# A change to a kernel

A Trainium2 kernel in raw Bass. Each change is traced through the code before it is run; then its result is given, and at the end why.

## The inputs

From the reference program:

~~~python
kernel_name = 'mk_seq_preln_d1_jaxref_r4_f90dc3'
~~~

The reference program's inputs, by name, type and shape:

~~~text
L0_attn_x: float32 [4, 1024, 256]
L0_attn_time_maa_k: float32 [1, 1, 256]
L0_attn_time_maa_v: float32 [1, 1, 256]
L0_attn_time_maa_r: float32 [1, 1, 256]
L0_attn_time_maa_g: float32 [1, 1, 256]
L0_attn_time_decay: float32 [16, 1]
L0_attn_time_faaaa: float32 [16, 1]
L0_attn_Wr: float32 [256, 256]
L0_attn_Wk: float32 [256, 256]
L0_attn_Wv: float32 [256, 256]
L0_attn_Wg: float32 [256, 256]
L0_attn_Wo: float32 [256, 256]
L0_attn_ln_w: float32 [256]
L0_attn_ln_b: float32 [256]
L0_ffn_gate_w: float32 [8, 256]
L0_ffn_w1: float32 [8, 256, 896]
L0_ffn_w2: float32 [8, 896, 256]
L0_ffn_w3: float32 [8, 256, 896]
~~~

## The kernel

This version passes the check below. Parts that the changes do not touch are left out, as marked.

~~~python
from contextlib import ExitStack
import numpy as np
import concourse.bass as bass
from concourse import mybir
F32 = mybir.dt.float32
F32R = mybir.dt.float32r
I32 = mybir.dt.int32
U32 = mybir.dt.uint32
ALU = mybir.AluOpType
ACT = mybir.ActivationFunctionType
AX_X = mybir.AxisListType.X
P = 128
B, T, C = 4, 1024, 256
NTOK = B * T
H = 16
N = C // H
KT = C // P
Q = P
TPS = 2
W = TPS * Q
STEPS = NTOK // W
SPB = T // W
HG = 4
NG = H // HG
GPS = TPS * NG
HPB = H // KT
LN_EPS = 1e-5
GN_EPS = 1e-5 * 64
E = 8
F = 896
FT = F // P
CAP = T * 2 // E * 5 // 4
SLOTS = B * CAP
ST = SLOTS // P
ROW = C + E + 1
DROP = 1.0e6
WP = 4
NW = KT * F
WPC = NW // WP
RING = 4
CHUNKS = [(0, 2), (2, 4), (6, 4)]
NCH = len(CHUNKS)
LAM_MIN, LAM_MAX, FAR = 1.0e-30, 1.0e3, -1.0e34
REST = CHUNKS[0][1]
COMMON = ST - REST
class At:
    alone = {}
    def __init__(self, const, reg=None, least=0):
        self.const, self.reg, self.least = const, reg, least
    def __sub__(self, k):
        return At(self.const - k, self.reg, self.least)
    def __add__(self, k):
        return At(self.const + k, self.reg, self.least)
    def count(self, per=1, more=0):
        v = per * self.const + more
        return v if self.reg is None else self.reg * per + v
    def wait(self, eng, sem, per=1, more=0):
        v = self.count(per, more)
        if self.reg is None:
            if v > 0:
                eng.wait_ge(sem, v)
        else:
            assert per * (self.least + self.const) + more > 0
            eng.wait_ge(sem, v)
            if eng in At.alone:
                eng.sem_inc(At.alone[eng], 1)
    def valid(self, n):
        return self.reg is not None or 0 <= self.const < n
class Chain:
    def __init__(self, eng, sem):
        self.eng, self.sem, self.n = eng, sem, 0
    def add(self, ins):
        self.n += 1
        ins.then_inc(self.sem, 1)
    def sync(self):
        self.eng.wait_ge(self.sem, self.n)
    def link(self, ins):
        self.add(ins)
        self.sync()
    def reset(self):
        if self.n:
            self.sync()
            self.eng.sem_inc(self.sem, -self.n)
            self.n = 0
def build(nc, x, maa, decay_row, decay_ch, u_row, wrT, wkT, wvT, wgT, woT, lnw, lnb, gateT, w1, w2, w3, out):
    disp = nc.dram_tensor("disp", [E * SLOTS, ROW], F32).ap()
    persist = ExitStack()
    with persist:
        def tensors(ctx):
            def sb(name, shape, dt=F32):
                return ctx.enter_context(nc.sbuf_tensor(name, shape, dt))
            def ps(name, shape):
                return ctx.enter_context(nc.psum_tensor(name, shape, F32))
            return sb, ps
        sems = {}
        def sem(name):
            if name not in sems:
                sems[name] = persist.enter_context(nc.semaphore(name))
            return sems[name]
        At.alone = {nc.sync: sem("sp_waited"), nc.gpsimd: sem("pool_waited")}
        sb, _ = tensors(persist)
        whi = [[sb(f"whi0_{m}", [P, NW], F32R) for m in range(3)]]
# ... lines 103 to 114 left out
def expert_views(w1, w3, w2):
    return [w1.rearrange("e (k p) f -> e p k f", p=P), w3.rearrange("e (k p) f -> e p k f", p=P),
            w2.rearrange("e (j p) c -> e p j c", p=P) if w2 is not None else None]
def phase_a(nc, sb, ps, ctx, sem, ident, x, maa, decay_row, decay_ch, u_row, weights, lnw, lnb, gateT, disp, out,
            whi, wlo, wraw, first_w, taken):
    x_ring = sb("x_ring", [P, RING, TPS, C])
    per = KT * C
    staged = [wraw[1][:, k * per:(k + 1) * per].rearrange("p (k c) -> p k c", k=KT) for k in range(NW // per)]
    w_in_sb = [*staged, *[sb(f"w_in_sb{k}", [P, KT, C])[:] for k in range(len(staged), 5)]]
    WV, WO = w_in_sb[2], w_in_sb[4]
# ... lines 125 to 156 left out
    EH = ST // 2
# ... lines 158 to 185 left out
    shift2 = sb("shift2", [P, TPS])
    z = sb("z", [P, KT, W])
    zg = sb("zg", [P, KT, W])
    x1 = [sb(f"x1_{k}", [P, TPS, C]) for k in range(2)]
# ... lines 190 to 192 left out
    rstd2 = sb("rstd2", [P, TPS])
    row = [sb(f"row{k}", [P, TPS, ROW]) for k in range(2)]
# ... lines 195 to 205 left out
    before = [sb(f"before{r}", [P, TPS + 1, E]) for r in range(2)]
    over = sb("over", [P, TPS, E])
# ... lines 208 to 219 left out
    SB = 3
    p_score = [pS[0][:], pS[1][:], pK[:, :].rearrange("p (h i) -> p h i", h=HG)]
    p_sums = pX[:, 0, 0:TPS * H].rearrange("p (t h) -> p t h", t=TPS)
    pO_tok = pO[:, :].rearrange("p (t c) -> p t c", t=TPS)
# ... lines 224 to 233 left out
    empty_out = sem("empty_out")
# ... lines 235 to 246 left out
    z_ready, zg_ready, wo_done = sem("z_ready"), sem("zg_ready"), sem("wo_done")
    x1_ready, x1_out, stat2_ready, rstd2_ready = sem("x1_ready"), sem("x1_out"), sem("stat2_ready"), sem("rstd2_ready")
    xn2_ready, x2t_done, x2T_ready = sem("xn2_ready"), sem("x2t_done"), sem("x2T_ready")
    logit_done, lsub_ready, lexp_ready, took_ready = sem("logit_done"), sem("lsub_ready"), sem("lexp_ready"), sem("took_ready")
    count_done, slot_ready, sent = sem("count_done"), sem("slot_ready"), [sem(f"sent{k}") for k in range(2)]
# ... lines 252 to 255 left out
    NCONST, NLATE = 1 + 4, 1 + 4
    x_view = x.rearrange("(s t p) c -> s p t c", t=TPS, p=P)
    out_view = out[0:NTOK, :].rearrange("(s t p) c -> s p t c", t=TPS, p=P)
    def walk(eng, step, before={}):
        for s in range(-1, SPB):
            if s in before:
                before[s]()
            step(At(s))
        with eng.Fori(SPB, STEPS - SPB + 1, SPB) as s0:
            for j in range(SPB):
                step(At(j, s0, SPB))
        for s in range(STEPS, STEPS + 3):
            if s in before:
                before[s]()
            step(At(s))
    with nc.Block() as block:
        @block.sync
        def _(sp):
# ... lines 274 to 281 left out
            def clear_table(half):
                sp.wait_ge(set_pool, 4)
                for e in range(half * E // 2, (half + 1) * E // 2):
                    for h in range(2):
                        first = e * SLOTS + h * EH * P
                        sp.dma_start(disp[first:first + EH * P, :].rearrange("(p t) c -> p (t c)", p=P),
                                     empty.rearrange("p t c -> p (t c)")).then_inc(empty_out, 16)
            def step(s):
                front, post = s, s - 2
                if post.valid(STEPS):
                    post.wait(sp, x1_ready, 1, 1)
                    post.wait(sp, x1_out, 16)
                    q = post.count()
                    dst = out_view[q] if post.reg is None else out_view[bass.ds(q, 1)].rearrange("o p t c -> p (o t) c")
                    sp.dma_start(dst, x1[post.const % 2][:]).then_inc(x1_out, 16)
                    new = post + RING
                    if new.valid(STEPS):
                        q = new.count()
                        src = x_view[q] if new.reg is None else x_view[bass.ds(q, 1)].rearrange("o p t c -> p (o t) c")
                        sp.dma_start(x_ring[:, new.const % RING], src).then_inc(x_in, 16)
                if front.valid(STEPS):
                    front.wait(sp, rT_ready, 1, 1)
                    front.wait(sp, att_done, GPS)
                    if front.const == 0 and front.reg is None:
                        sp.wait_ge(set_pool, 2)
                    for h in range(HPB):
                        sp.dma_start(r_heads[h * N:(h + 1) * N, :, h, :], rT[h * N:(h + 1) * N, :, :]).then_inc(heads_ready, 16)
            def first_weights():
                sp.wait_ge(empty_out, 16 * 2 * E)
                for m in range(2):
                    sp.dma_start(wraw[m][:].rearrange("p (k f) -> p k f", k=KT),
                                 expert_views(*first_w, None)[m][0]).then_inc(w_in[m], 16)
# ... lines 314 to 317 left out
        def _(pool):
# ... lines 319 to 339 left out
                chain.sync()
                bd = blockdiag[:].rearrange("p (g n) -> p g n", n=N)
                chain.link(nc.gpsimd.affine_select(out=bd, in_=bd, compare_op=ALU.is_ge, fill=0.0,
                                                   base=0, pattern=[[-N, P // N], [0, N]], channel_multiplier=1))
                chain.link(nc.gpsimd.affine_select(out=bd, in_=bd, compare_op=ALU.is_ge, fill=0.0,
                                                   base=N - 1, pattern=[[N, P // N], [0, N]], channel_multiplier=-1))
                chain.reset()
                nc.gpsimd.engine_nop().then_inc(set_pool, 1)
            def empty_rows():
                chain.link(nc.gpsimd.memset(empty, 0.0))
                chain.link(nc.gpsimd.tensor_copy(empty[:, :, ROW - 1].bitcast(I32), empty_i[:]))
                chain.reset()
                nc.gpsimd.engine_nop().then_inc(set_pool, 1)
            def scatter(send):
                send.wait(pool, slot_ready, 1, 1)
                if send.reg is None and send.const == 0:
                    pool.wait_ge(empty_out, 16 * 2 * E)
                pool.wait_ge(set_pool, 1)
                for k in range(2):
                    for t in range(TPS):
                        nc.gpsimd.indirect_dma_start(
                            disp, bass.IndirectOffsetOnAxis(ap=slot_i[send.const % 2][:, k, t:t + 1], axis=0),
                            row[send.const % 2][:, t, :], None,
                            bounds_check=E * SLOTS - 1, oob_is_err=False).then_inc(sent[send.const % 2], 16)
            def step(s):
                nxt, front, post, send = s + 1, s, s - 2, s - 3
                if post.valid(STEPS):
                    post.wait(pool, wo_done)
                    post.wait(pool, z_ready, 1, 1)
                    nc.gpsimd.tensor_tensor(zg[:], z[:], gT[post.const % 2][:], ALU.mult).then_inc(zg_ready, 1)
                if s.reg is None and s.const == STEPS + 1:
                    scatter(send - 1)
                first = s.reg is None and s.const == 0
                def norm():
                    nxt.wait(pool, stat1_ready, 1, 1)
                    pool.wait_ge(set_pool, 1)
                    chain.add(nc.gpsimd.tensor_scalar(nmean1[:], mv1[:, :, 0], -1.0, None, ALU.mult))
                    chain.link(nc.gpsimd.tensor_scalar(var1[:], mv1[:, :, 1], LN_EPS, None, ALU.add))
                    nxt.wait(pool, xn_ready)
                    chain.link(nc.gpsimd.tensor_tensor(rstd1[:], var1[:], mhalf[:, 0:TPS], ALU.pow))
                    nc.gpsimd.tensor_tensor(shift1[:], nmean1[:], rstd1[:], ALU.mult).then_inc(rstd1_ready, 1)
                if nxt.valid(STEPS) and not first:
                    norm()
                if front.valid(STEPS):
                    front.wait(pool, diff_ready, 1, 1)
                    front.wait(pool, mix_ready[3])
# ... lines 386 to 395 left out
                    chain.add(nc.gpsimd.tensor_scalar(nmean2[:], mv2[:, :, 0], -1.0, None, ALU.mult))
                    chain.link(nc.gpsimd.tensor_scalar(var2[:], mv2[:, :, 1], LN_EPS, None, ALU.add))
                    post.wait(pool, xn2_ready)
                    chain.link(nc.gpsimd.tensor_tensor(rstd2[:], var2[:], mhalf[:, 0:TPS], ALU.pow))
                    nc.gpsimd.tensor_tensor(shift2[:], nmean2[:], rstd2[:], ALU.mult).then_inc(rstd2_ready, 1)
                if front.valid(STEPS):
                    front.wait(pool, hi_ready[3], 1, 1)
                    nc.gpsimd.tensor_tensor(mix_lo[3][:], mixt[:], mix_hi[3][:].bitcast(F32), ALU.subtract).then_inc(mix_ready[3], 1)
                    front.wait(pool, intra_done, GPS)
                    front.wait(pool, rT_ready, 1, 1)
                    if first:
                        pool.wait_ge(set_act, 2)
                    nc.gpsimd.tensor_tensor(
                        r_dec[:].rearrange("p k (t i) -> p k t i", i=Q), rT[:].rearrange("p k (t i) -> p k t i", i=Q),
                        rdecay[:].unsqueeze(2).to_broadcast([P, KT, TPS, Q]), ALU.mult).then_inc(rdec_ready, 1)
                if send.valid(STEPS) and s.const != STEPS:
                    scatter(send)
                if s.reg is None and s.const in (STEPS, STEPS + 1):
                    m = s.const - STEPS
                    for q in range(WP):
                        cut = slice(q * WPC, (q + 1) * WPC)
                        pool.wait_ge(whi_ready, WP * m + q + 1)
                        nc.gpsimd.tensor_tensor(wlo[m][:, cut], wraw[m][:, cut], whi[m][:, cut].bitcast(F32),
                                                ALU.subtract).then_inc(wlo_ready, 1)
                chain.reset()
            walk(pool, step, {0: tables, 1: empty_rows})
            for k in range(2):
                pool.wait_ge(sent[k], 16 * TPS * STEPS)
        @block.scalar
        def _(act):
            for dst, src in ((lam_row, decay_row), (lam_ch, decay_ch)):
                nc.scalar.dma_start(dst[:], src).then_inc(decay_in, 16)
            act.wait_ge(decay_in, 32)
            nc.scalar.activation(lam_row[:], lam_row[:], ACT.Exp)
            nc.scalar.activation(lam_ch[:], lam_ch[:], ACT.Exp).then_inc(set_act, 1)
            def decay_tables():
                act.wait_ge(set_dve, 1)
                nc.scalar.activation(dmask[:], dmask[:], ACT.Exp)
                for k in range(KT):
                    nc.scalar.activation(rdecay[:, k, :], colf[:], ACT.Exp, scale=lam_ch[:, k:k + 1])
                nc.scalar.activation(kdecay[:], lam_row[:], ACT.Exp, scale=rest[:, 0:1])
                nc.scalar.activation(sdecay[:], lam_ch[:], ACT.Exp, scale=-float(Q)).then_inc(set_act, 1)
            def weights_high(ks):
                act.wait_ge(const_in, 16 * NCONST)
                for k in ks:
                    if k == 2:
                        act.wait_ge(set_dve, 2)
                    nc.scalar.copy(w_hi[k][:], w_in_sb[k]).then_inc(w_hi_ready, 1)
            def step(s):
                nxt, front, att, post, send = s + 1, s, s - 1, s - 2, s - 3
                first = s.reg is None and s.const == 0
                def norm():
                    nxt.wait(act, rstd1_ready, 1, 1)
                    nxt.wait(act, xt_done)
                    xa = x_ring[:, nxt.const % RING]
                    for t in range(TPS):
                        ins = nc.scalar.activation(xn[:, t, :], xa[:, t, :], ACT.Identity,
                                                   scale=rstd1[:, t:t + 1], bias=shift1[:, t:t + 1])
                    ins.then_inc(xn_ready, 1)
                def mixing_hi(front, k):
                    front.wait(act, mixed_ready[k], 1, 1)
                    front.wait(act, proj_done[k])
                    nc.scalar.copy(mix_hi[k][:], mixt[:] if k == 3 else mixed[k % 2][:]).then_inc(hi_ready[k], 1)
                if front.valid(STEPS):
                    front.wait(act, xt_done, 1, 1)
                    front.wait(act, mixed_ready[2])
                    front.wait(act, mixed_ready[3])
                    nc.scalar.copy(xT[front.const % 2][:, :, 1:], pX[:]).then_inc(xT_ready, 1)
                    if first:
                        weights_high(range(2, 4))
                if send.valid(STEPS):
                    send.wait(act, lsub_ready, 1, 1)
                    nc.scalar.activation(lexp[:], lsub[:], ACT.Exp).then_inc(lexp_ready, 1)
                if nxt.valid(STEPS) and not first:
                    norm()
                if front.valid(STEPS):
                    for k in (0, 1, 3):
                        if k == 3 and first:
                            decay_tables()
                        mixing_hi(front, k)
                if att.valid(STEPS):
                    att.wait(act, intra_done, GPS, GPS)
                    att.wait(act, ssum_done)
                    nc.scalar.activation(ysq[:], pY[:], ACT.Square).then_inc(ysq_ready, 1)
                if post.valid(STEPS):
                    post.wait(act, rstd2_ready, 1, 1)
                    post.wait(act, sent[post.const % 2], 16 * TPS, -16 * TPS * (post.const % 2))
                    post.wait(act, x2t_done, 1, -1)
                    for t in range(TPS):
                        ins = nc.scalar.activation(row[post.const % 2][:, t, 0:C], x1[post.const % 2][:, t, :], ACT.Identity,
                                                   scale=rstd2[:, t:t + 1], bias=shift2[:, t:t + 1])
                    ins.then_inc(xn2_ready, 1)
                if att.valid(STEPS):
                    att.wait(act, z_ready)
                    nc.scalar.copy(yn[:], pY[:]).then_inc(y_ready, 1)
                if front.valid(STEPS):
                    mixing_hi(front, 2)
                if front.valid(STEPS):
                    front.wait(act, proj_done[0], 1, 1)
                    front.wait(act, heads_ready, 16 * HPB)
                    front.wait(act, rdec_ready)
                    nc.scalar.copy(rT[:], pA[:]).then_inc(rT_ready, 1)
                    if first:
                        norm()
                if att.valid(STEPS):
                    att.wait(act, gvar_ready, 1, 1)
                    att.wait(act, spread_done)
                    nc.scalar.activation(grstd[:].rearrange("p t (h n) -> p (t h) n", n=N),
                                         gvar[:].unsqueeze(2).to_broadcast([P, TPS * H, N]), ACT.Sqrt).then_inc(grstd_ready, 1)
                if front.valid(STEPS):
                    front.wait(act, proj_done[1], 1, 1)
                    front.wait(act, att_done, GPS)
                    nc.scalar.copy(kT[:], pB[:]).then_inc(kT_ready, 1)
                if post.valid(STEPS):
                    post.wait(act, x2t_done, 1, 1)
                    post.wait(act, logit_done)
                    nc.scalar.copy(x2T[:], pO_ch).then_inc(x2T_ready, 1)
                if front.valid(STEPS):
                    front.wait(act, proj_done[2], 1, 1)
                    front.wait(act, intra_done, GPS)
                    nc.scalar.copy(v_pad[:, :, :, 0:4:3, :].rearrange("p t m a n -> p (t m) a n"),
                                   pA_tok.rearrange("p t (m a n) -> p (t m) a n", a=2, n=N)).then_inc(v_ready, 1)
                    front.wait(act, proj_done[3], 1, 1)
                    front.wait(act, zg_ready, 1, -1)
                    nc.scalar.activation(gT[front.const % 2][:], pB[:], ACT.Gelu).then_inc(gT_ready, 1)
                if att.valid(STEPS):
                    att.wait(act, yn_ready, 1, 1)
                    act.wait_ge(late_in, 16 * NLATE)
                    att.wait(act, zg_ready)
                    for k in range(KT):
                        ins = nc.scalar.activation(z[:, k, :], yn[:, k, :], ACT.Identity,
                                                   scale=lnw_sb[:, k:k + 1], bias=lnb_sb[:, k:k + 1])
                    ins.then_inc(z_ready, 1)
            def first_high():
                for m in range(2):
                    act.wait_ge(w_in[m], 16)
                    for q in range(WP):
                        cut = slice(q * WPC, (q + 1) * WPC)
                        nc.scalar.copy(whi[m][:, cut], wraw[m][:, cut]).then_inc(whi_ready, 1)
            walk(act, step, {0: lambda: weights_high(range(2)), STEPS: first_high})
        @block.vector
        def _(dve):
# ... lines 538 to 546 left out
            def decay_logs():
                dve.wait_ge(set_act, 1)
                for lam in (lam_ch, lam_row):
                    chain.add(nc.vector.tensor_scalar(lam[:], lam[:], LAM_MAX, LAM_MIN, ALU.min, ALU.max))
                chain.sync()
                nc.vector.tensor_tensor(dmask[:], lam_row[:].unsqueeze(2).to_broadcast([P, H, Q]),
                                        lag[:].unsqueeze(1).to_broadcast([P, H, Q]), ALU.mult).then_inc(set_dve, 1)
            def weights_low(ks):
                for k in ks:
                    dve.wait_ge(w_hi_ready, k + 1)
                    nc.vector.tensor_tensor(w_lo[k][:], w_in_sb[k], w_hi[k][:].bitcast(F32), ALU.subtract).then_inc(w_lo_ready, 1)
            def center_v():
                dve.wait_ge(const_in, 16 * NCONST)
                wv4 = WV.rearrange("p k (h n) -> p (k h) n", n=N)
                chain.link(nc.vector.reduce_sum(vmean[:], wv4, axis=AX_X))
                chain.link(nc.vector.tensor_scalar(vmean[:], vmean[:], 1.0 / N, None, ALU.mult))
                nc.vector.tensor_tensor(wv4, wv4, vmean[:].unsqueeze(2).to_broadcast([P, KT * H, N]), ALU.subtract).then_inc(set_dve, 1)
                weights_low([0])
                chain.reset()
            def before_first():
                decay_logs()
                center_v()
            def slot_tables():
                dve.wait_ge(set_pool, 3)
                chain.add(nc.vector.tensor_copy(iota_e[:], iota_i[:]))
                chain.add(nc.vector.tensor_copy(base[:], base_i[:]))
                chain.link(nc.vector.tensor_copy(base0[:], base_i[:]))
            def bonus(half):
                dve.wait_ge(late_in, 16 * NLATE)
                dve.wait_ge(set_act, 2)
                for h in range(half * H // 2, (half + 1) * H // 2):
                    ins = nc.vector.scalar_tensor_tensor(dmask[:, h, :], ident[:], u_sb[:, h:h + 1], dmask[:, h, :],
                                                         ALU.mult, ALU.add)
                chain.link(ins)
            def ln_stats(src, stats, mv):
                for t in range(TPS):
                    chain.add(nc.vector.bn_stats(stats[:, t, :], src[:, t, :]))
                chain.sync()
            def mixing(s, k):
                if k == 2:
                    s.wait(dve, mix_ready[0], 1, 1)
                else:
                    s.wait(dve, mix_ready[2 if k == 0 else 1])
                for c in range(KT):
                    ins = nc.vector.scalar_tensor_tensor(mixed[k % 2][:, c, :], diff[:, c, :], maa_sb[:, k, c:c + 1],
                                                         xT[s.const % 2][:, c, 1:], ALU.mult, ALU.add)
                ins.then_inc(mixed_ready[k], 1)
            def mixing_lo(s, k):
                s.wait(dve, hi_ready[k], 1, 1)
                nc.vector.tensor_tensor(mix_lo[k][:], mixed[k % 2][:], mix_hi[k][:].bitcast(F32), ALU.subtract).then_inc(mix_ready[k], 1)
            def step(s):
# ... lines 598 to 612 left out
                def mask_scores(g):
                    att.wait(dve, att_done, GPS, g + 1)
                    att.wait(dve, intra_done, GPS, g - 3)
                    q = g % NG
                    nc.vector.tensor_tensor(attm[g % 4][:], p_score[g % SB], dmask[:, q * HG:(q + 1) * HG, :],
                                            ALU.mult).then_inc(attm_ready, 1)
# ... lines 619 to 720 left out
                if o:
                    post.wait(dve, wo_done, 1, 1)
                    post.wait(dve, x1_out, 16, -16)
                    post.wait(dve, xn2_ready)
                    src = x_ring[:, post.const % RING]
                    nc.vector.tensor_tensor(x1[par_p][:], src, pO_tok, ALU.add).then_inc(x1_ready, 1)
                if a:
                    mask_scores(5)
# ... lines 729 to 745 left out
                if first:
                    norm_stats()
                if r and (a or f):
                    route()
                if first:
# ... lines 751 to 755 left out
                if a:
                    att.wait(dve, ssum_done, 1, 1)
                    att.wait(dve, grstd_ready)
                    chain.link(nc.vector.tensor_scalar(gvar[:], pX[:, 0, 0:TPS * H], 1.0 / N, GN_EPS, ALU.mult, ALU.add))
# ... lines 760 to 773 left out
                if first:
                    bonus(1)
                    slot_tables()
                if r and (a or f):
                    slots()
                chain.reset()
            walk(dve, step, {0: before_first, 2: lambda: dve.wait_ge(set_pool, 4)})
            nc.vector.tensor_tensor(taken[:], base[:], base0[:], ALU.subtract).then_inc(taken_ready, 1)
            dve.wait_ge(taken_ready, 1)
        @block.tensor
        def _(pe):
            pe.wait_ge(set_pool, 1)
            def project(s, k, dst):
                s.wait(pe, mix_ready[k], 1, 1)
                if s.reg is None and s.const == 0:
                    pe.wait_ge(w_lo_ready, k + 1)
                for m in range(KT):
                    for c in range(KT):
                        cut = slice(m * P, (m + 1) * P)
                        nc.tensor.matmul(dst[:, m, :], w_hi[k][:, c, cut], mix_hi[k][:, c, :], start=(c == 0), stop=False)
                        nc.tensor.matmul(dst[:, m, :], w_hi[k][:, c, cut], mix_lo[k][:, c, :], start=False, stop=False)
                        ins = nc.tensor.matmul(dst[:, m, :], w_lo[k][:, c, cut], mix_hi[k][:, c, :], start=False, stop=(c == KT - 1))
                ins.then_inc(proj_done[k], 1)
            def v_block(t, c):
                return v_pad[:, t, c * HPB // 2:(c + 1) * HPB // 2, 0:4:3, :]
            def group_norm(att, front):
                att.wait(pe, ysq_ready, 1, 1)
                if front.valid(STEPS):
                    front.wait(pe, xT_ready, 1, 1)
                att.wait(pe, yn_ready)
                heads = blockdiag[:].rearrange("p (h n) -> p h n", n=N)[:, :, 0]
                for t in range(TPS):
                    for k in range(KT):
                        ins = nc.tensor.matmul(p_sums[:, t, k * HPB:(k + 1) * HPB], ysq[:, k, t * Q:(t + 1) * Q], heads,
                                               start=True, stop=True)
                ins.then_inc(ssum_done, 1)
            def spread(att):
                att.wait(pe, grstd_ready, 1, 1)
                for t in range(TPS):
                    for k in range(KT):
                        ins = nc.tensor.transpose(pX[:, k, t * Q:(t + 1) * Q], grstd[:, t, k * P:(k + 1) * P], ident[:])
                ins.then_inc(spread_done, 1)
            def step(s):
                front, att, post, send = s, s - 1, s - 2, s - 3
                def count(send):
                    if send.valid(STEPS):
                        send.wait(pe, took_ready, 1, 1)
                        if att.valid(STEPS):
                            att.wait(pe, attm_ready, GPS, GPS)
                        send.wait(pe, slot_ready)
                        r = send.const % 2
                        cnt = pS[0][:, 0, 0:TPS * E]
                        nc.tensor.matmul(pS[0][:, 0, 0:(TPS + 1) * E], ones[:], before[r][:].rearrange("p t e -> p (t e)"), start=True, stop=False)
                        nc.tensor.matmul(cnt, tri[:], took[r][:].rearrange("p t e -> p (t e)"), start=False, stop=True).then_inc(count_done, 1)
                if s.reg is None and s.const == 1:
                    pe.wait_ge(late_in, 16 * NLATE)
                    pe.wait_ge(set_pool, 3)
                if not att.valid(STEPS) and not post.valid(STEPS):
                    count(send)
                if front.valid(STEPS):
                    front.wait(pe, xn_ready, 1, 1)
                    front.wait(pe, yn_ready, 1, -1)
                    front.wait(pe, xT_ready)
                    for t in range(TPS):
                        for c in range(KT):
                            ins = nc.tensor.transpose(pX[:, c, t * Q:(t + 1) * Q], xn[:, t, c * P:(c + 1) * P], ident[:])
                    ins.then_inc(xt_done, 1)
                if att.valid(STEPS):
                    att.wait(pe, kdec_ready, 1, 1)
                    att.wait(pe, v_ready, 1, 1)
                    for t in range(TPS):
                        for c in range(KT):
                            ins = nc.tensor.matmul(p_kv[:, t, c, :], k_dec[:, t, c * P:(c + 1) * P], v_block(t, c),
                                                   start=True, stop=True)
                    ins.then_inc(kv_done, 1)
                    att.wait(pe, y_ready)
                    att.wait(pe, rdec_ready, 1, 1)
                    att.wait(pe, kT_ready, 1, 1)
                    att.wait(pe, heads_ready, 16 * HPB, 16 * HPB)
                    def across(t):
                        att.wait(pe, state_ready, TPS, t)
                        for c in range(KT):
                            nc.tensor.matmul(pY[:, c, t * Q:(t + 1) * Q], state[t][:, c, :], r_dec[:, c, t * Q:(t + 1) * Q],
                                             start=(t == 0 and c == 0), stop=False, skip_group_check=True)
                    def scores(g):
                        t, q = divmod(g, NG)
                        c, h = divmod(q * HG, HPB)
                        att.wait(pe, attm_ready, GPS, g - SB + 1)
                        if g == 0 and send.valid(STEPS):
                            send.wait(pe, slot_ready)
                        if g == 1 and send.valid(STEPS):
                            send.wait(pe, lsub_ready, 1, 1)
                        nc.tensor.matmul(p_score[g % SB], kT[:, c, t * Q:(t + 1) * Q], r_heads[:, c, h:h + HG, t * Q:(t + 1) * Q],
                                         start=True, stop=True).then_inc(att_done, 1)
                    def within(g):
                        t, q = divmod(g, NG)
                        att.wait(pe, attm_ready, GPS, g + 1)
                        for h in range(HG):
                            c, pos = divmod(q * HG + h, HPB)
                            ins = nc.tensor.matmul(pY[pos // 2 * 2 * N:(pos // 2 + 1) * 2 * N, c, t * Q:(t + 1) * Q],
                                                   v_pad[:, t, (q * HG + h) // 2, pos % 2 * 2:(pos % 2 + 1) * 2, :].rearrange("p a n -> p (a n)"),
                                                   attm[g % 4][:, h, :], start=False, stop=(g == GPS - 1 and h == HG - 1), skip_group_check=True)
                        ins.then_inc(intra_done, 1)
                    LEAD = SB - 1
                    across(0)
                    for g in range(LEAD):
                        scores(g)
                    for g in range(LEAD, NG + 1):
                        scores(g)
                        within(g - LEAD)
                if post.valid(STEPS):
                    post.wait(pe, zg_ready, 1, 1)
                    post.wait(pe, x2T_ready)
                    for t in range(TPS):
                        for c in range(KT):
                            ins = nc.tensor.matmul(pO_tok[:, t, :], zg[:, c, t * Q:(t + 1) * Q], WO[:, c, :],
                                                   start=(c == 0), stop=(c == KT - 1))
                    ins.then_inc(wo_done, 1)
                    if not att.valid(STEPS):
                        count(send)
                if att.valid(STEPS):
                    across(1)
                    for g in range(NG + 1, GPS):
                        scores(g)
                        within(g - LEAD)
                    for g in range(GPS - LEAD, GPS):
                        within(g)
                if front.valid(STEPS):
                    front.wait(pe, state_ready, TPS)
                    project(front, 0, pA)
                if att.valid(STEPS):
                    group_norm(att, front)
                if front.valid(STEPS):
                    front.wait(pe, gT_ready)
                    project(front, 1, pB)
                if post.valid(STEPS):
                    post.wait(pe, xn2_ready, 1, 1)
                    for t in range(TPS):
                        for c in range(KT):
                            ins = nc.tensor.transpose(pO_ch[:, c, t * Q:(t + 1) * Q], row[post.const % 2][:, t, c * P:(c + 1) * P], ident[:])
                    ins.then_inc(x2t_done, 1)
                if front.valid(STEPS):
                    front.wait(pe, mix_ready[2], 1, 1)
                    if front.reg is None and front.const == 0:
                        pe.wait_ge(w_lo_ready, 3)
                    front.wait(pe, rT_ready, 1, 1)
                    for t in range(TPS):
                        for c in range(KT):
                            cut = slice(t * Q, (t + 1) * Q)
                            nc.tensor.matmul(pA_tok[:, t, :], mix_hi[2][:, c, cut], w_hi[2][:, c, :], start=(c == 0), stop=False)
                            nc.tensor.matmul(pA_tok[:, t, :], mix_hi[2][:, c, cut], w_lo[2][:, c, :], start=False, stop=False)
                            ins = nc.tensor.matmul(pA_tok[:, t, :], mix_lo[2][:, c, cut], w_hi[2][:, c, :], start=False, stop=(c == KT - 1))
                    ins.then_inc(proj_done[2], 1)
                if att.valid(STEPS):
                    count(send)
                    spread(att)
                if front.valid(STEPS):
                    front.wait(pe, kT_ready, 1, 1)
                    front.wait(pe, kdec_ready)
                    if att.valid(STEPS):
                        att.wait(pe, attm_ready, GPS, GPS)
                    for t in range(TPS):
                        for c in range(KT):
                            ins = nc.tensor.transpose(pK_tok[:, t, c * P:(c + 1) * P], kT[:, c, t * Q:(t + 1) * Q], ident[:])
                    ins.then_inc(kt_done, 1)
                    project(front, 3, pB)
                if post.valid(STEPS):
                    post.wait(pe, x2T_ready, 1, 1)
                    if att.valid(STEPS):
                        att.wait(pe, attm_ready, GPS, GPS)
                    for t in range(TPS):
                        for c in range(KT):
                            ins = nc.tensor.matmul(p_logit[:, t, :], x2T[:, c, t * Q:(t + 1) * Q], gate_sb[:, c, :],
                                                   start=(c == 0), stop=(c == KT - 1))
                    ins.then_inc(logit_done, 1)
            walk(pe, step)
def phase_b(nc, sb, ps, ctx, sem, ident, whi, wlo, wraw, w1, w2, w3, taken, disp, out):
    CW = max(n for _, n in CHUNKS) * P
# ... lines 952 to 960 left out
    NY = 4
# ... lines 962 to 964 left out
    py = [ps(f"py{k}", [P, 512]) for k in range(2)]
# ... lines 966 to 975 left out
    HPE = NCH * FT
    TB = 2 * NCH - 1
    rows_view = disp.rearrange("(e t p) c -> e p t c", e=E, p=P)
    w_view = expert_views(w1, w3, w2)
    def row_of(view, e):
        i = e.count()
        return view[i] if e.reg is None else view[bass.ds(i, 1)].squeeze(0)
    def pair(e):
        u = e.const % 2
        return e - u, u
    def where_taken(eng, e, tiles, work, other):
        i = e.count()
        n = eng.value_load(taken[0:1, i:i + 1] if e.reg is None else taken[0:1, bass.ds(i, 1)])
        with eng.If(n > tiles * P):
            work()
        with eng.Else():
            other()
    def pass_over(eng, e, *signals):
        for s, at, per, by in signals:
            e.wait(eng, s, per, at)
            eng.sem_inc(s, by)
    def run(eng, step):
        for e in range(2):
            step(At(e))
        with eng.Fori(2, E - 3, 2) as e0:
            for u in range(2):
                step(At(u, e0, 2))
        for e in range(E - 2, E):
            step(At(e))
    def banks():
        for c, (t0, n) in [*enumerate(CHUNKS)][1:] + [(0, CHUNKS[0])]:
            if n * P * KT <= 512:
                yield c, range(KT), range(t0, t0 + n)
            else:
                for k in range(KT):
                    yield c, range(k, k + 1), range(t0, t0 + n)
    ROW_LOADS = [CHUNKS[1], CHUNKS[2], CHUNKS[0]]
    BANKS = list(banks())
    assert len(BANKS) == TB
    LAST_BANK = [max(i for i, b in enumerate(BANKS) if b[0] == c) for c in range(NCH)]
    def bank_of(i, n):
        _, ks, ts = BANKS[i]
        w = len(ts) * P
        src = pt[n % 2][:, 0:len(ks) * w].rearrange("p (k s) -> p k s", k=len(ks))
        cut = (slice(None), slice(ks[0], ks[-1] + 1), slice(ts[0] * P, ts[0] * P + w))
        return src, cut
    def added_before(eng, e, more):
        even, u = pair(e)
        for r in range(NY):
            n = len(range(r, ST * u + more, NY))
            even.wait(eng, added[r], 16 * ST // NY, 16 * n)
# ... lines 1027 to 1029 left out
            def load_rows(e):
                e.wait(sp, turned, TB)
                e.wait(sp, rows_used, 2)
                for k, (t0, n) in enumerate(ROW_LOADS):
                    src = (t0 - REST) % ST
                    sp.dma_start(xtok[:, t0:t0 + n, :], row_of(rows_view, e)[:, src:src + n, :]).then_inc(rows_in[k], 16)
            def load_weights(e, m):
                even, u = pair(e)
                k = (3 * u + m) % 2
                e.wait(sp, wlo_ready, 3 * WP, WP * (m - 1))
                dst = wraw[k][:].rearrange("p (k f) -> p k f", k=KT if m < 2 else FT)
                sp.dma_start(dst, row_of(w_view[m], e)).then_inc(w_in[k], 16)
            load_rows(At(0))
            load_weights(At(0), 2)
            def step(e):
                nxt = e + 1
                if nxt.valid(E):
                    for m in range(2):
                        load_weights(nxt, m)
                    load_rows(nxt)
                    load_weights(nxt, 2)
# ... lines 1051 to 1053 left out
            def keep_index(e):
                for k in range(3):
                    e.wait(pool, rows_in[k], 16, 16)
                pool.wait_ge(rows_in[0], 16)
                nc.gpsimd.tensor_copy(index[e.const % 2][:], xtok[:, :, ROW - 1].bitcast(I32)).then_inc(index_ready, 1)
                e.wait(pool, index_ready, 1, 1)
                pool.sem_inc(rows_used, 1)
            def split_lo(e, m):
                u = pair(e)[1]
                k = (3 * u + m) % 2
                for q in range(WP):
                    cut = slice(q * WPC, (q + 1) * WPC)
                    e.wait(pool, whi_ready, 3 * WP, WP * m + q + 1)
                    pool.wait_ge(rows_in[0], 16)
                    nc.gpsimd.tensor_tensor(wlo[e.const % 2][m][:, cut], wraw[k][:, cut], whi[e.const % 2][m][:, cut].bitcast(F32),
                                            ALU.subtract).then_inc(wlo_ready, 1)
# ... lines 1070 to 1078 left out
                def add(t):
                    j = ST * u + t
                    e.wait(pool, ysb_ready, ST, t + 1)
                    pool.wait_ge(rows_in[0], 16)
                    nc.gpsimd.indirect_dma_start(
                        out, bass.IndirectOffsetOnAxis(ap=index[e.const % 2][:, t:t + 1], axis=0),
                        ysb[j % NY][:], None, compute_op=ALU.add).then_inc(added[j % NY], 16)
# ... lines 1086 to 1093 left out
            def split_hi(e, m, q):
                even, u = pair(e)
                cut = slice(q * WPC, (q + 1) * WPC)
                even.wait(act, w_in[(3 * u + m) % 2], 24, 16 * ((3 * u + m) // 2 + 1))
                if m < 2:
                    e.wait(act, h_done, HPE, -HPE)
                else:
                    e.wait(act, ffn_done, ST, -ST)
                nc.scalar.copy(whi[e.const % 2][m][:, cut], wraw[(3 * u + m) % 2][:, cut]).then_inc(whi_ready, 1)
            def turn_hi(e, i):
                u = e.const % 2
                src, cut = bank_of(i, TB * u + i)
                e.wait(act, turned, TB, i + 1)
                nc.scalar.copy(xh[cut], src).then_inc(xh_ready, 1)
            def gate(e, c, f):
                k = (pair(e)[1] * HPE + c * FT + f) % 2
                w = CHUNKS[c][1] * P
                e.wait(act, h_done, HPE, c * FT + f + 1)
                e.wait(act, hid_ready, HPE, c * FT + f - 1)
                nc.scalar.activation(gated[k][:, 0:w], p1[k][:, 0:w], ACT.Silu).then_inc(gated_ready, 1)
            def hidden_hi(e, c, f):
                u = pair(e)[1]
                k = (u * HPE + c * FT + f) % 2
                w = CHUNKS[c][1] * P
                e.wait(act, hid_ready, HPE, c * FT + f + 1)
                if f == 0:
                    free_hidden(act, e, c)
                nc.scalar.copy(hh[(u * NCH + c) % 2][:, f, 0:w], hid[k][:, 0:w]).then_inc(hh_ready, 1)
            def scale_out(e, t):
                j = ST * pair(e)[1] + t
                even, u = pair(e)
                e.wait(act, ffn_done, ST, t + 1)
                e.wait(act, weight_ready, 1, 1)
                if e.reg is not None or ST * e.const + t >= NY:
                    even.wait(act, added[j % NY], 16 * ST // NY, 16 * (j // NY))
                nc.scalar.activation(ysb[j % NY][:], py[j % 2][:, 0:C], ACT.Copy, scale=weight[e.const % 2][:, t:t + 1]).then_inc(ysb_ready, 1)
            def hidden(e, c, pieces):
                for f in range(FT):
                    gate(e, c, f)
                    if f:
                        hidden_hi(e, c, f - 1)
                        if pieces:
                            split_hi(e + 1, *pieces.pop(0))
                hidden_hi(e, c, FT - 1)
            def scale_chunk(e, c):
                t0, n = CHUNKS[c]
                for t in range(t0, t0 + n):
                    scale_out(e, t)
            def scale_rest(e, t):
                def work():
                    scale_out(e, t)
                    if t + 1 < REST:
                        scale_rest(e, t + 1)
                where_taken(act, e, COMMON + t, work, lambda: pass_over(act, e, (ysb_ready, t, ST, REST - t)))
# ... lines 1148 to 1156 left out
                def hidden_rest():
                    turn_hi(e, TB - 1)
                    hidden(e, 0, [])
# ... lines 1160 to 1173 left out
            def free_hidden(eng, e, c):
                n = c - 2 if c >= 2 else c - 2 + NCH
                past = e if c >= 2 else e - 1
                t0, cnt = CHUNKS[n]
                past.wait(eng, ffn_done, ST, t0 + cnt)
# ... lines 1179 to 1181 left out
            def turn_lo(e, i):
                src, cut = bank_of(i, TB * (e.const % 2) + i)
                e.wait(dve, xh_ready, TB, i + 1)
                nc.vector.tensor_tensor(xl[cut], src, xh[cut].bitcast(F32), ALU.subtract).then_inc(xl_ready, 1)
            def keep_weight(e):
                for k in range(3):
                    e.wait(dve, rows_in[k], 16, 16)
                e.wait(dve, ysb_ready, ST, -ST)
                col = e.count(1, C)
                src = xtok[:, :, col] if e.reg is None else xtok[:, :, bass.ds(col, 1)].squeeze(2)
                nc.vector.tensor_scalar(weight[e.const % 2][:], src, 1.0, None, ALU.mult).then_inc(weight_ready, 1)
                e.wait(dve, weight_ready, 1, 1)
                dve.sem_inc(rows_used, 1)
            def hidden_value(e, c, f):
                k = (pair(e)[1] * HPE + c * FT + f) % 2
                w = CHUNKS[c][1] * P
                e.wait(dve, gated_ready, HPE, c * FT + f + 1)
                e.wait(dve, hl_ready, HPE, c * FT + f - 1)
                nc.vector.tensor_tensor(hid[k][:, 0:w], gated[k][:, 0:w], p3[k][:, 0:w], ALU.mult).then_inc(hid_ready, 1)
            def hidden_lo(e, c, f):
                u = pair(e)[1]
                k = (u * HPE + c * FT + f) % 2
                w = CHUNKS[c][1] * P
                e.wait(dve, hh_ready, HPE, c * FT + f + 1)
                s = (u * NCH + c) % 2
                nc.vector.tensor_tensor(hl[s][:, f, 0:w], hid[k][:, 0:w], hh[s][:, f, 0:w].bitcast(F32),
                                        ALU.subtract).then_inc(hl_ready, 1)
            def hidden(e, c):
                for f in range(FT):
                    hidden_value(e, c, f)
                    if f:
                        hidden_lo(e, c, f - 1)
                hidden_lo(e, c, FT - 1)
# ... lines 1215 to 1222 left out
                def hidden_rest():
                    turn_lo(e, TB - 1)
                    hidden(e, 0)
# ... lines 1226 to 1236 left out
            def turn(e, i):
                n = TB * (e.const % 2) + i
                _, ks, ts = BANKS[i]
                e.wait(pe, rows_in[next(k for k, (t0, n) in enumerate(ROW_LOADS) if t0 <= ts[0] < t0 + n)], 16, 16)
                e.wait(pe, xl_ready, TB, i - 1)
                src, _ = bank_of(i, n)
                for a, k in enumerate(ks):
                    for b, t in enumerate(ts):
                        ins = nc.tensor.transpose(src[:, a, b * P:(b + 1) * P], xtok[:, t, k * P:(k + 1) * P], ident[:])
                ins.then_inc(turned, 1)
# ... lines 1247 to 1281 left out
            def down_chunk(e, c):
                t0, n = CHUNKS[c]
                for t in range(t0, t0 + n):
                    down(e, t)
            def down_rest(e, t):
                def work():
                    down(e, t)
                    if t + 1 < REST:
                        down_rest(e, t + 1)
                where_taken(pe, e, COMMON + t, work, lambda: pass_over(pe, e, (ffn_done, t, ST, REST - t)))
# ... lines 1292 to 1295 left out
                def up_rest():
                    turn(e, TB - 1)
                    up(e, 0)
# ... lines 1299 to 1311 left out
def kernel(**inputs):
# ... lines 1313 to 1315 left out
    def by_channel(v):
        return v.reshape(KT, P).T
    att = "L0_attn_"
# ... lines 1319 to 1332 left out
    args = [nc.dram_tensor(k, v.shape, mybir.dt.from_np(v.dtype), kind="ExternalInput").ap() for k, v in arrays.items()]
    args.append(nc.dram_tensor("out", [NTOK + SLOTS, C], F32, kind="ExternalOutput").ap())
# ... lines 1335 to 1338 left out
~~~

## The check

Each version is built for the chip and then run in the instruction-level simulator with its race detector on. The run must end, and the outputs must be finite and agree with the reference within bounds. A version can fail by a data race, a semaphore race, a deadlock, NaN or inf, wrong values, a read of memory that it has not written, or a refusal by the build. The simulator fills memory that was never written with NaN and refuses most reads of bytes that still belong to an earlier tile.

## Change 1, to the kernel above

~~~diff
--- before.py
+++ after.py
@@ -352,8 +352,6 @@
                 nc.gpsimd.engine_nop().then_inc(set_pool, 1)
             def scatter(send):
                 send.wait(pool, slot_ready, 1, 1)
-                if send.reg is None and send.const == 0:
-                    pool.wait_ge(empty_out, 16 * 2 * E)
                 pool.wait_ge(set_pool, 1)
                 for k in range(2):
                     for t in range(TPS):
@@ -367,7 +365,7 @@
                     post.wait(pool, wo_done)
                     post.wait(pool, z_ready, 1, 1)
                     nc.gpsimd.tensor_tensor(zg[:], z[:], gT[post.const % 2][:], ALU.mult).then_inc(zg_ready, 1)
-                if s.reg is None and s.const == STEPS + 1:
+                if (send - 1).valid(STEPS):
                     scatter(send - 1)
                 first = s.reg is None and s.const == 0
                 def norm():
@@ -408,8 +406,6 @@
                     nc.gpsimd.tensor_tensor(
                         r_dec[:].rearrange("p k (t i) -> p k t i", i=Q), rT[:].rearrange("p k (t i) -> p k t i", i=Q),
                         rdecay[:].unsqueeze(2).to_broadcast([P, KT, TPS, Q]), ALU.mult).then_inc(rdec_ready, 1)
-                if send.valid(STEPS) and s.const != STEPS:
-                    scatter(send)
                 if s.reg is None and s.const in (STEPS, STEPS + 1):
                     m = s.const - STEPS
                     for q in range(WP):
@@ -418,7 +414,10 @@
                         nc.gpsimd.tensor_tensor(wlo[m][:, cut], wraw[m][:, cut], whi[m][:, cut].bitcast(F32),
                                                 ALU.subtract).then_inc(wlo_ready, 1)
                 chain.reset()
+                if s.reg is None and s.const == SPB - 1:
+                    pool.wait_ge(empty_out, 16 * 2 * E)
             walk(pool, step, {0: tables, 1: empty_rows})
+            scatter(At(STEPS - 1))
             for k in range(2):
                 pool.wait_ge(sent[k], 16 * TPS * STEPS)
         @block.scalar
@@ -473,19 +472,18 @@
                         if k == 3 and first:
                             decay_tables()
                         mixing_hi(front, k)
+                if post.valid(STEPS):
+                    post.wait(act, rstd2_ready, 1, 1)
+                    post.wait(act, sent[post.const % 2], 16 * TPS, -16 * TPS * (post.const % 2))
+                    post.wait(act, x2t_done, 1, -1)
+                    for t in range(TPS):
+                        ins = nc.scalar.activation(row[post.const % 2][:, t, 0:C], x1[post.const % 2][:, t, :], ACT.Identity,
+                                                   scale=rstd2[:, t:t + 1], bias=shift2[:, t:t + 1])
+                    ins.then_inc(xn2_ready, 1)
                 if att.valid(STEPS):
                     att.wait(act, intra_done, GPS, GPS)
                     att.wait(act, ssum_done)
                     nc.scalar.activation(ysq[:], pY[:], ACT.Square).then_inc(ysq_ready, 1)
-                if post.valid(STEPS):
-                    post.wait(act, rstd2_ready, 1, 1)
-                    post.wait(act, sent[post.const % 2], 16 * TPS, -16 * TPS * (post.const % 2))
-                    post.wait(act, x2t_done, 1, -1)
-                    for t in range(TPS):
-                        ins = nc.scalar.activation(row[post.const % 2][:, t, 0:C], x1[post.const % 2][:, t, :], ACT.Identity,
-                                                   scale=rstd2[:, t:t + 1], bias=shift2[:, t:t + 1])
-                    ins.then_inc(xn2_ready, 1)
-                if att.valid(STEPS):
                     att.wait(act, z_ready)
                     nc.scalar.copy(yn[:], pY[:]).then_inc(y_ready, 1)
                 if front.valid(STEPS):
@@ -846,6 +844,17 @@
                             ins = nc.tensor.matmul(p_kv[:, t, c, :], k_dec[:, t, c * P:(c + 1) * P], v_block(t, c),
                                                    start=True, stop=True)
                     ins.then_inc(kv_done, 1)
+                if post.valid(STEPS):
+                    post.wait(pe, zg_ready, 1, 1)
+                    post.wait(pe, x2T_ready)
+                    for t in range(TPS):
+                        for c in range(KT):
+                            ins = nc.tensor.matmul(pO_tok[:, t, :], zg[:, c, t * Q:(t + 1) * Q], WO[:, c, :],
+                                                   start=(c == 0), stop=(c == KT - 1))
+                    ins.then_inc(wo_done, 1)
+                    if not att.valid(STEPS):
+                        count(send)
+                if att.valid(STEPS):
                     att.wait(pe, y_ready)
                     att.wait(pe, rdec_ready, 1, 1)
                     att.wait(pe, kT_ready, 1, 1)
@@ -881,16 +890,6 @@
                     for g in range(LEAD, NG + 1):
                         scores(g)
                         within(g - LEAD)
-                if post.valid(STEPS):
-                    post.wait(pe, zg_ready, 1, 1)
-                    post.wait(pe, x2T_ready)
-                    for t in range(TPS):
-                        for c in range(KT):
-                            ins = nc.tensor.matmul(pO_tok[:, t, :], zg[:, c, t * Q:(t + 1) * Q], WO[:, c, :],
-                                                   start=(c == 0), stop=(c == KT - 1))
-                    ins.then_inc(wo_done, 1)
-                    if not att.valid(STEPS):
-                        count(send)
                 if att.valid(STEPS):
                     across(1)
                     for g in range(NG + 1, GPS):
~~~

### Trace

1. The hunks, in order.
 - `scatter` loses its `empty_out` wait.
 - The Pool call `scatter(send - 1)` becomes general (token step s-4), touching `row`, `slot_i`, `disp` and `sent`.
 - The later `scatter(send)` goes.
 - Pool waits `empty_out` at the end of step SPB-1 = 3, and `scatter(At(STEPS - 1))` follows the walk.
 - The ScalarE block writing `row` (`xn2_ready`) moves ahead of `ysq`.
 - The `wo` matmuls into `pO_tok` move from after the first score half to between `kv_done` and the `y_ready` wait.

2. Is every step scattered once? STEPS = 16 and SPB = 4. The walk peels s = -1..3, loops s0 = 4, 8, 12, then peels 16..18. s = 4 gives `send - 1` = 0, s = 15 gives 11, and s = 16, 17, 18 give 12, 13, 14. The call after the walk gives 15. For s ≤ 3, `valid` rejects the negative index. In the loop the offset is j-4 and `least` is 4, so `slot_ready` is asserted on j+1 > 0. Parity of j-4 equals parity of the real step because s0 is a multiple of 4. Coverage is exact.

3. Can a scatter meet the clearing DMAs of `disp`? Scatter 0 runs at s = 4. Pool passed `pool.wait_ge(empty_out, 16 * 2 * E)` = 256 after step 3, equal to E × 2 DMAs × 16. All are complete then, since the full count is required. The call site of `clear_table` is left out, but the old wait sat inside Pool step 3 and the new one is later in that same step, so nothing Pool supplied before it is now withheld.

4. Do the `sent` counts still match? A scatter adds 2 × 2 × 16 = 64. ScalarE at post = 2 (s = 4) waits `sent[0]` ≥ 64, scatter 0. At post = 3 it waits `sent[1]` ≥ 96-32 = 64, scatter 1. At post = 15 (s = 17) it waits 448 = 7 × 64, scatters 1..13; scatter 13 is issued at Pool s = 17. The final wait, 512 per parity, is 8 scatters each.

5. That wait now needs a scatter of the same Pool step. Does it close a cycle? Pool order in step s is zg, scatter(s-4), norm, the `mixt` part of the front work, rstd2, then the rest of the front work. Scatter needs `slot_ready` ≥ s-3. PE `scores(0)` in step s needs that same count, and `count(s-4)` sits in PE step s-1. Nothing there needs ScalarE step s. The slot code itself is left out.

6. Can slower scattering let `row` or `slot_i` be overwritten? `row[p%2]` columns 0..C-1 are written after the `sent` wait covering p-2. The next slot computation for that parity depends on logits(p), hence `x2t_done`, hence `xn2_ready`, hence that `sent` wait. The router columns follow the same chain where they depend on the logits; the rest of their writers are left out. This also keeps increments for p from mixing into the wait for p-2.

7. Does early `wo` see ready data? `zg_ready` ≥ post+1 needs `z_ready`, made at the tail of ScalarE step s-1, which needs `spread_done` and `proj_done[3]` of PE step s-1. Pool zg comes before scatter, so a late slot cannot hold it. Before `wo`, PE waits only `xn_ready`, `xT_ready`, `kdec_ready` and `v_ready`, all for earlier work. WO is covered by `late_in` at s = 1; the first `wo` is at s = 2.

8. Is `pO` free? `post.wait(pe, x2T_ready)` says ScalarE finished reading the previous `pO_ch`. That transpose followed `xn2_ready`, which follows `x1_ready`'s data through the statistics, so VectorE had read the previous `pO_tok`. New `pO_ch` transposes still wait `xn2_ready` of this post. No bank conflict appears. `across`, with its `y_ready` wait, stays after; nested functions remain defined before use. At s = 17, `wo` then `count(14)` keep their order.

9. ScalarE now waits `rstd2_ready` before producing `ysq`. Could `rstd2` need `ysq`? `ysq` feeds `group_norm`, `ssum_done` and VectorE's gvar. VectorE computes x1 before `mask_scores(5)`, well before the printed `ssum_done` wait. The place of the second statistics is in omitted lines: if they stood after that wait, a deadlock would follow; the printed lines do not show that. Pool's preceding norm depends on `stat1_ready`, which ScalarE norm already needs ahead of both blocks. `mixing_hi` for k = 3 remains ahead. Masks 5..7 need PE scores and `intra_done`, and neither waits on `ysq`.

10. Is x1 still protected when read earlier? ScalarE enters only after `shift2` signals, downstream of x1 statistics. VectorE's next write waits `xn2_ready`, and the store waits `x1_ready`. The `x2t_done` wait protects `row` against earlier transposes.

11. The forecast is a pass. The riskiest access is the `row` rewrite after the delayed scatter, closed by `post.wait(act, sent[post.const % 2], ...)`. The remaining risk is a deadlock through the omitted statistics placement.

Verdict before the run: it passes the check (chance of passing: 83 in 100).

### Result

The version passed the check.

## Why change 1 passed

A near version failed with a data race:

~~~text
RaceCondition: Single-core race (core 0)
WRITE(disp) without proper synchronization with prior op WRITE(disp) that updates empty_out to 208, but this WRITE only waited on empty_out >= 128. Both are SDMA packets (numbered per (queue, engine) ring, over the whole run, in the order their producers registered them): prior is packets on HWDGE queue of SP (qSPDynamicHW) engines 0,1,2,3,4,5,6,7,8,9,10,11,12,13,14,15 (#50 on engine 0); current is packet #0 on SWDGE queue 0 (qPoolDynamic) engine 0: different DMA queues, and nothing but a waited semaphore orders packets across queues. Remedy: wait the earlier DMA's semaphore before issuing the [cut]
[cut]
~~~

From that version to this one:

~~~diff
--- before.py
+++ after.py
@@ -353,6 +353,4 @@
             def scatter(send):
                 send.wait(pool, slot_ready, 1, 1)
-                if send.reg is None and send.const == 0:
-                    pool.wait_ge(empty_out, 16 * 2 * E)
                 pool.wait_ge(set_pool, 1)
                 for k in range(2):
@@ -417,4 +415,6 @@
                                                 ALU.subtract).then_inc(wlo_ready, 1)
                 chain.reset()
+                if s.reg is None and s.const == SPB - 1:
+                    pool.wait_ge(empty_out, 16 * 2 * E)
             walk(pool, step, {0: tables, 1: empty_rows})
             scatter(At(STEPS - 1))
~~~

The easiest place to break was the first scatter into `disp` meeting SP's clearing DMAs. Delaying the scatter by a step moves scatter 0 from the peeled trip s = 3 to s = 4. That trip is inside `Fori`, where the index is `At(j - 4, s0, SPB)` and `reg` is set.

The old guard `if send.reg is None and send.const == 0:` then never fires: the scatters issued without a register are numbers 12 to 15. The near version kept that dead guard. Its message shows a scatter packet with only `empty_out >= 128` behind it, while the clear reaching 208 was unordered. 128 is half of the 16 DMAs; if half 0 is issued first, 208 is half 1's fifth DMA (e = 6, h = 0). Where the 128 comes from is not printed.

The passing version waits `16 * 2 * E` = 256 at the end of Pool's peeled step `SPB - 1` = 3, ahead of the loop and every scatter. The deciding rules come from the message, "nothing but a waited semaphore orders packets across queues", and from the Trainium skill's DMA page: only the full increment says the data has landed.

Row reuse stays closed by ScalarE's `sent` wait. The early `wo` matmuls keep their `zg_ready` and `x2T_ready` waits.

The trace in hindsight. The forecast was right. Step 3 decided it: 256 is awaited after Pool step 3 and scatter 0 comes at s = 4. It did not say that the old guard would have been dead in the loop, which is what the near version shows.

Step 7 is false in "PE waits only `xn_ready`, `xT_ready`, `kdec_ready` and `v_ready`": PE also waits `front.wait(pe, yn_ready, 1, -1)`. For s ≥ 2 that `yn_ready` count is s - 1, which ScalarE step s - 1 already waits for before the `z` that this `wo` needs, so its conclusion stands.

Steps 5, 6 and 9 leaned on left-out slot, router and second-statistics code. The pass settles the deadlock doubt of step 9 for the simulator; no run on a chip is shown.

To carry over. When a call is delayed by a step in a walk that mixes peeled trips and a register loop, recheck every `reg is None` guard: the trip it was meant for may now lie inside the loop, taking its one-time wait away.
